# Patch embedding, relative-position attention and a sixteen-expert switch layer

A Trainium2 kernel in raw Bass, and a series of changes to it. Each change is traced through the code, then its result is given.

The kernel runs four phases in order: `prepare` builds weights and constants, `tower` embeds and attends, `place` turns the routing into slot indices, and `experts` applies one expert matrix per token. `tower` walks 48 groups of 384 tokens. In it PE multiplies, ACT rounds and exponentiates, DVE does sums and maxima, the pool engine normalises, and SP moves patches, position scores and results. Semaphores with counts that grow with the group number order the hand-overs, and SP sends the position scores through the DRAM scratch `io["shift"]` to shift them into `scores`. `store_normed` and `store_unrouted` write each token's 512 normalised columns, four copies of its gate reciprocal and its unrouted result to `io["rows"]`, and the result also to `io["out"]`. `experts` gathers 176 tiles of 128 slots through an 11-slot ring, computes the expert output, and scatters the finished rows to `io["out"]`.

## The inputs

The reference program's inputs, by name, type and shape:

~~~text
x: float32 [32, 3, 384, 384]
L0_tok_w: float32 [512, 768]
L0_tok_b: float32 [512]
L0_attn_Wqkv: float32 [1536, 512]
L0_attn_Wr: float32 [512, 512]
L0_attn_Wo: float32 [512, 512]
L0_attn_ln_gamma: float32 [512]
L0_attn_ln_beta: float32 [512]
L0_attn_r_w_bias: float32 [8, 64]
L0_attn_r_r_bias: float32 [8, 64]
L0_ffn_switch_w: float32 [16, 512]
L0_ffn_switch_b: float32 [16]
L0_ffn_expert_w: float32 [16, 512, 512]
L0_ffn_expert_b: float32 [16, 512]
~~~

## The kernel

This version passes the check below. Parts that the changes do not touch are left out, as marked.

~~~python
from contextlib import ExitStack
import numpy as np
import concourse.bass as bass
from concourse import mybir
P = 128
IMAGES, CHANNELS, SIDE, PATCH = 32, 3, 384, 16
POSITIONS = (SIDE // PATCH) ** 2
QUADS = P // IMAGES
TILES = POSITIONS // QUADS
TPG = 3
GROUPS = TILES // TPG
GTOK = TPG * P
D = 512
DC = D // P
KC = CHANNELS * PATCH * PATCH // P
HEADS, DH = 8, 64
PAIRS = HEADS // 2
BLOCKS = 2 * TPG * PAIRS
EXPERTS = 16
TOKENS = IMAGES * POSITIONS
CAPACITY = int(1.2 * TOKENS / EXPERTS)
TPE = -(-CAPACITY // P)
SLOT_TILES = EXPERTS * TPE
DUMP = TOKENS
XROW = D + 4
ROW = XROW + D
EPS = 1e-5
PADDED = IMAGES + 1
BLOCK_STRIDE = P * PADDED
F32, F32R, BF16, I32 = mybir.dt.float32, mybir.dt.float32r, mybir.dt.bfloat16, mybir.dt.int32
ALU, ACT, AX = mybir.AluOpType, mybir.ActivationFunctionType, mybir.AxisListType
def wait(eng, sem, value):
    if not isinstance(value, int) or value > 0:
        eng.wait_ge(sem, value)
def hold_until(eng, waits, passed):
    for sem, value in waits:
        if not isinstance(value, int) or value > 0:
            eng.wait_ge(sem, value)
            eng.sem_inc(passed, 1)
def prepare(nc, io, sb):
    ctx = ExitStack()
    with ctx:
        def buf(name, shape, dt=F32):
            return ctx.enter_context(nc.sbuf_tensor(name, shape, dt))
        def sem(name):
            return ctx.enter_context(nc.semaphore(name))
        tok_raw = buf("tok_raw", [P, KC, D])
        qkv_raw = buf("qkv_raw", [P, DC, 3 * D])
        qkv_scaled = buf("qkv_scaled", [P, DC, 3 * D])
        out_raw = buf("out_raw", [P, DC, D])
        wr_raw = buf("wr_raw", [P, DC, D])
        sinusoid = buf("sinusoid", [P, DC, IMAGES])
        gamma = buf("gamma", [P, DC])
        beta = buf("beta", [P, DC])
        w_bias = buf("w_bias", [P, PAIRS])
        r_bias = buf("r_bias", [P, PAIRS])
        bias_gap = buf("bias_gap", [P, PAIRS])
        gap_cols = buf("gap_cols", [P, PAIRS, P])
        zeros = buf("zeros", [P, ROW])
        proj_ps = ctx.enter_context(nc.psum_tensor("proj_ps", [P, 2, D], F32))
        gap_ps = ctx.enter_context(nc.psum_tensor("gap_ps", [P, 2, D], F32))
        tok_in, qkv_in, out_in, small_in, wr_in = (sem(f"{n}_in") for n in ("tok", "qkv", "out", "small", "wr"))
        zeros_set, zeros_out, scaled, his, los = (sem(n) for n in ("zeros_set", "zeros_out", "scaled", "his", "los"))
        projected, rk_ready, gap_ready, gap_mm, prep_done, pt_zero = (
            sem(n) for n in ("projected", "rk_ready", "gap_ready", "gap_mm", "prep_done", "pt_zero"))
        block = ctx.enter_context(nc.Block())
        @block.sync
        def _(sp):
            sp.dma_start(tok_raw[:], io["tok_wT"]).then_inc(tok_in, 16)
            sp.dma_start(qkv_raw[:], io["qkv_wT"]).then_inc(qkv_in, 16)
            sp.dma_start(out_raw[:], io["out_wT"]).then_inc(out_in, 16)
            sp.dma_start(wr_raw[:], io["wr_wT"]).then_inc(wr_in, 16)
            sp.wait_ge(zeros_set, 1)
            sp.dma_start(io["shift"].rearrange("(p n) -> p n", p=P),
                         zeros[:, 0:BLOCKS * BLOCK_STRIDE // P]).then_inc(zeros_out, 16)
            sp.dma_start(io["rows"][DUMP:DUMP + P, :], zeros[:]).then_inc(zeros_out, 16)
            sp.wait_ge(zeros_out, 32)
        @block.scalar
# ... lines 79 to 93 left out
        def _(dve):
# ... lines 95 to 97 left out
            dve.wait_ge(prep_done, 1)
            dve.tensor_copy(gap_cols[:], bias_gap[:].unsqueeze(2).broadcast_to([P, PAIRS, P])).then_inc(gap_ready, 1)
            for c in range(KC):
                dve.wait_ge(his, c + 1)
# ... lines 102 to 115 left out
        def _(pool):
            pool.memset(sb["half"][:], -0.5).then_inc(pt_zero, 1)
            pool.memset(sb["probsT"][:], 0.0).then_inc(pt_zero, 1)
            pool.wait_ge(qkv_in, 16)
            pool.wait_ge(small_in, 160)
            for c in range(DC):
                pool.tensor_scalar(qkv_scaled[:, c, :], qkv_raw[:, c, :], gamma[:, c:c + 1], None, ALU.mult).then_inc(scaled, 1)
        @block.tensor
        def _(pe):
# ... lines 125 to 139 left out
            for par in range(2):
                rows = slice(par * DH, (par + 1) * DH)
                for n in range(PAIRS):
                    last = pe.matmul(gap_ps[:, par, n * IMAGES:(n + 1) * IMAGES], gap_cols[rows, n, :],
                                     sb["rk"][rows, n, :], start=True, stop=True)
            last.then_inc(gap_mm, 1)
def tower(nc, io, sb):
    ctx = ExitStack()
    with ctx:
        def buf(name, shape, dt=F32):
            return ctx.enter_context(nc.sbuf_tensor(name, shape, dt))
        def sem(name):
            return ctx.enter_context(nc.semaphore(name))
# ... lines 153 to 188 left out
        wide_ps = ctx.enter_context(nc.psum_tensor("wide_ps", [P, 2, D], F32))
        turn_ps = ctx.enter_context(nc.psum_tensor("turn_ps", [P, 2, D], F32))
        ac_ps = ctx.enter_context(nc.psum_tensor("ac_ps", [P, 2, D], F32))
        bd_ps = ctx.enter_context(nc.psum_tensor("bd_ps", [P, 2, D], F32))
# ... lines 193 to 203 left out
        def _(pe):
            def three(out, a_hi, a_lo, b_hi, b_lo, first, last):
                pe.matmul(out, a_hi, b_hi, start=first, stop=False)
                pe.matmul(out, a_hi, b_lo, start=False, stop=False)
                return pe.matmul(out, a_lo, b_hi, start=False, stop=last)
# ... lines 209 to 261 left out
            def position_scores(g):
                pe.wait_ge(s["qk_ready"], 2 * DC * g + DC)
                wait(pe, s["bd_ready"], g)
                for par in range(2):
                    rows = slice(par * DH, (par + 1) * DH)
# ... lines 267 to 272 left out
            def values(g):
                for t in range(TPG):
                    if t == 0:
                        wait(pe, s["h2_ready"], TPG * g)
                    elif t == 1:
                        wait(pe, s["logits_read"], g)
                    else:
                        pe.wait_ge(s["v_ready"], TPG * g + 1)
# ... lines 281 to 297 left out
            def attend(g, first):
                pe.wait_ge(s["v_ready"], TPG * g + TPG)
                pe.wait_ge(s["probsT_ready"], QUADS * g + QUADS)
                for c in range(DC):
                    if c >= 2:
# ... lines 303 to 328 left out
            def step(i, first, last):
                queries_keys(i)
                if not first:
                    gate(i - 1, False)
                position_scores(i)
                values(i)
                content_scores(i)
                if not last:
                    tokenize(i + 1, False)
                attend(i, first)
                if not last:
                    turn_u(i + 1, False)
                project(i, last)
# ... lines 342 to 349 left out
        def _(act):
            def patches_hi(g, t):
                act.wait_ge(x_loaded[t], 16 * g + 16)
                wait(act, s["tok_mm"], TPG * g - TPG + t + 1)
                act.activation(x_hi[:, t, :], x_raw[:, t, :], ACT.Copy).then_inc(s["x_his"], 1)
            def scale_u(g, first):
                act.wait_ge(s["coef_ready"], g + 1)
                if not first:
                    wait(act, s["gate_mm"], g - 1)
                for t in range(TPG):
                    act.activation(u[:, t, :], h[:, t, :], ACT.Identity, bias=coef[:, 3, t:t + 1],
                                   scale=coef[:, 2, t:t + 1]).then_inc(s["u_ready"], 1)
            def activations_hi(g):
                for c in range(DC):
                    act.wait_ge(s["uT_mm"], DC * g + c + 1)
                    act.activation(wT_hi[:, c, :], turn_ps[:, c % 2, 0:GTOK], ACT.Copy).then_inc(s["w_his"], 1)
            def query_key(g, e):
                act.wait_ge(s["qk_mm"], 2 * DC * g + e + 1)
                act.activation((qT if e < DC else kT)[:, e % DC, :], turn_ps[:, e % 2, 0:GTOK], ACT.Identity,
                               bias=sb["qkv_b"][:, e:e + 1]).then_inc(s["qk_ready"], 1)
            def normalise(g, t):
                if t == 0:
                    act.wait_ge(s["coef2_ready"], g + 1)
                    wait(act, s["xf_stored"], 16 * g)
                    wait(act, s["outd_ready"], TPG * g)
                act.activation(xf[:, t, 0:D], resid[:, t, :], ACT.Identity, bias=coef2[:, 1, t:t + 1],
                               scale=coef2[:, 0, t:t + 1]).then_inc(s["xf_ready"], 1)
            def xf_turned(g):
                for c in range(DC):
                    act.wait_ge(s["xfT_mm"], DC * g + c + 1)
                    act.activation(xfT[:, c, :], turn_ps[:, c % 2, 0:GTOK], ACT.Copy).then_inc(s["xfT_ready"], 1)
                act.wait_ge(s["gate_centred"], g + 1)
                act.activation(gate_exp[:], logits[:], ACT.Exp).then_inc(s["gate_exped"], 1)
            def values(g):
                for t in range(TPG):
                    act.wait_ge(s["v_mm"], TPG * g + t + 1)
                    act.activation(v[:, t, :], wide_ps[:, t % 2, :], ACT.Copy).then_inc(s["v_ready"], 1)
            def exponentials(g):
                act.wait_ge(s["centred"], g + 1)
                act.activation(scores[:], scores[:], ACT.Exp, scale=DH ** -0.5).then_inc(s["exped"], 1)
            def attention_hi(g, c):
                act.wait_ge(s["pv_mm"], DC * g + c + 1)
                act.activation(attnT_hi[:, c, :], turn_ps[:, c % 2, 0:GTOK], ACT.Identity,
                               bias=sb["qkv_b"][:, 2 * DC + c:2 * DC + c + 1]).then_inc(s["attn_his"], 1)
            def step(i, first, last):
                for e in range(DC):
                    query_key(i, e)
                    if not first and e < TPG:
                        normalise(i - 1, e)
                for e in range(DC, 2 * DC):
                    if not last and e < DC + TPG:
                        patches_hi(i + 1, e - DC)
                    query_key(i, e)
                if not first:
                    xf_turned(i - 1)
                values(i)
                exponentials(i)
                attention_hi(i, 0)
                attention_hi(i, 1)
                if not last:
                    scale_u(i + 1, False)
                attention_hi(i, 2)
                attention_hi(i, 3)
                if not last:
                    activations_hi(i + 1)
# ... lines 415 to 426 left out
        def _(dve):
            def patches_lo(g, t):
                dve.wait_ge(s["x_his"], TPG * g + t + 1)
                dve.tensor_sub(x_lo[:, t, :], x_raw[:, t, :], x_hi[:, t, :].bitcast(F32)).then_inc(s["x_los"], 1)
            def tokens(g, t):
                dve.wait_ge(s["tok_mm"], TPG * g + t + 1)
                if t == 0:
                    wait(dve, s["u_ready"], TPG * g)
                    wait(dve, s["resid_ready"], TPG * g)
                dve.tensor_add(h[:, t, :], wide_ps[:, (t + 1) % 2, :], sb["tok_b"][:]).then_inc(s["h_ready"], 1)
                dve.wait_ge(s["h_ready"], TPG * g + t + 1)
                dve.bn_stats(stats[:, t, :], h[:, t, :]).then_inc(s["stats_ready"], 1)
                if t == TPG - 1:
                    hold_until(dve, [(s["stats_ready"], 2 * TPG * g + TPG)], dve_passed)
                    for k in range(TPG):
                        dve.bn_aggr(mv[:, k, :], stats[:, k, :]).then_inc(s["stats_ready"], 1)
            def activations_lo(g):
                for c in range(DC):
                    dve.wait_ge(s["w_his"], DC * g + c + 1)
                    dve.tensor_sub(wT_lo[:, c, :], turn_ps[:, c % 2, 0:GTOK], wT_hi[:, c, :].bitcast(F32)).then_inc(s["w_los"], 1)
            def gate_logits(g):
                dve.wait_ge(s["gate_mm"], g + 1)
                dve.tensor_add(logits[:], wide_ps[:, 1, 0:TPG * EXPERTS].rearrange("p (t e) -> p t e", t=TPG),
                               sb["gate_b"][:].unsqueeze(1).broadcast_to([P, TPG, EXPERTS])).then_inc(s["logits_read"], 1)
                dve.wait_ge(s["logits_read"], g + 1)
                dve.reduce_max(gate_max[:], logits[:], AX.X).then_inc(s["gate_maxed"], 1)
                dve.wait_ge(s["gate_maxed"], g + 1)
                dve.tensor_sub(logits[:], logits[:], gate_max[:].unsqueeze(2).broadcast_to([P, TPG, EXPERTS])).then_inc(s["gate_centred"], 1)
            def gate_choice(g):
                dve.wait_ge(s["gate_centred"], g + 1)
                dve.tensor_scalar(cand[:], logits[:], 0.0, float(EXPERTS), ALU.is_lt, ALU.mult).then_inc(s["cand_a"], 1)
                dve.wait_ge(s["cand_a"], g + 1)
                dve.tensor_add(cand[:], cand[:], sb["expert_ids"][:].unsqueeze(1).broadcast_to([P, TPG, EXPERTS])).then_inc(s["cand_b"], 1)
                dve.wait_ge(s["gate_exped"], g + 1)
                dve.reduce_sum(gate_sum[:], gate_exp[:], AX.X).then_inc(s["gate_summed"], 1)
                dve.wait_ge(s["cand_b"], g + 1)
                dve.tensor_reduce(sb["route"][:, bass.ds(TPG * g, TPG)], cand[:], axis=AX.X, op=ALU.min)
                dve.wait_ge(s["gate_summed"], g + 1)
                dve.reciprocal(xf[:, :, D:XROW], gate_sum[:].unsqueeze(2).broadcast_to([P, TPG, XROW - D])).then_inc(s["gate_p"], 1)
                dve.wait_ge(s["gate_p"], g + 1)
                for t in range(TPG):
                    dve.scalar_tensor_tensor(out=resid[:, t, :], in0=xf[:, t, 0:D], scalar=xf[:, t, D:D + 1],
                                             in1=resid[:, t, :], op0=ALU.mult, op1=ALU.add).then_inc(s["outd_ready"], 1)
            def position_scores(g):
                dve.wait_ge(s["bd_mm"], g + 1)
                wait(dve, s["bd_stored"], 16 * g)
                for par in range(2):
                    ins = dve.tensor_add(bd[:, par, :, :, :].rearrange("p t n r -> p t (n r)"),
                                         bd_ps[:, par, 0:GTOK].rearrange("p (t m) -> p t m", t=TPG),
                                         sb["bd_const"][:, par, :, :].rearrange("p n r -> p (n r)").unsqueeze(1)
                                         .broadcast_to([P, TPG, PAIRS * IMAGES]))
                ins.then_inc(s["bd_ready"], 1)
            def scores_max(g):
                dve.wait_ge(s["ac_mm"], g + 1)
                dve.wait_ge(s["bd_shifted"], 16 * QUADS * g + 16 * QUADS)
                dve.tensor_add(scores5, ac_ps[:, :, 0:GTOK], scores5).then_inc(s["sum_ready"], 1)
                dve.wait_ge(s["sum_ready"], g + 1)
                dve.reduce_max(row_max[:], scores[:], AX.X).then_inc(s["max_ready"], 1)
            def scores_sum(g):
                dve.wait_ge(s["exped"], g + 1)
                dve.reduce_sum(row_sum[:], scores[:], AX.X).then_inc(s["rowsum_ready"], 1)
                dve.wait_ge(s["rowsum_ready"], g + 1)
                dve.reciprocal(row_inv[:], row_sum[:]).then_inc(s["inv_ready"], 1)
            def turn_probs(g):
                dve.wait_ge(s["probs_ready"], g + 1)
                wait(dve, s["pv_mm"], DC * g)
                for q in range(QUADS):
                    rows = slice(q * IMAGES, (q + 1) * IMAGES)
                    dve.transpose(probsT[rows, :, rows], scores[rows, :, :]).then_inc(s["probsT_ready"], 1)
            def attention_lo(g):
                for c in range(DC):
                    dve.wait_ge(s["attn_his"], DC * g + c + 1)
                    dve.scalar_tensor_tensor(out=attnT_lo[:, c, :], in0=turn_ps[:, c % 2, 0:GTOK],
                                             scalar=sb["qkv_b"][:, 2 * DC + c:2 * DC + c + 1],
                                             in1=attnT_hi[:, c, :].bitcast(F32), op0=ALU.add, op1=ALU.subtract
                                             ).then_inc(s["attn_los"], 1)
            def residual(g):
                for t in range(TPG):
# ... lines 505 to 509 left out
                    dve.bn_stats(stats2[:, t, :], resid[:, t, :]).then_inc(s["stats2_ready"], 1)
                hold_until(dve, [(s["stats2_ready"], 2 * TPG * g + TPG)], dve_passed)
                for t in range(TPG):
                    dve.bn_aggr(mv2[:, t, :], stats2[:, t, :]).then_inc(s["stats2_ready"], 1)
            def step(i, first, last):
                if not last:
                    for t in range(TPG):
                        patches_lo(i + 1, t)
                if not first:
                    gate_logits(i - 1)
                position_scores(i)
                if not first:
                    gate_choice(i - 1)
                scores_max(i)
                if not last:
                    tokens(i + 1, 0)
                scores_sum(i)
                if not last:
                    tokens(i + 1, 1)
                turn_probs(i)
                if not last:
                    tokens(i + 1, 2)
                attention_lo(i)
                if not last:
                    activations_lo(i + 1)
                residual(i)
# ... lines 536 to 547 left out
        def _(pool):
            def coefficients(g):
                var, mean = mv[:, :, 1], mv[:, :, 0]
                steps = [
                    lambda: pool.tensor_scalar(work[:, 0, :], var, EPS, None, ALU.add),
                    lambda: pool.tensor_tensor(work[:, 1, :], work[:, 0, :], sb["half"][:], ALU.pow),
                    lambda: pool.tensor_tensor(work[:, 2, :], var, work[:, 1, :], ALU.mult),
                    lambda: pool.tensor_tensor(work[:, 3, :], work[:, 2, :], work[:, 1, :], ALU.mult),
                    lambda: pool.tensor_scalar(work[:, 4, :], work[:, 3, :], EPS, None, ALU.add),
                    lambda: pool.tensor_tensor(work[:, 5, :], work[:, 4, :], sb["half"][:], ALU.pow),
                    lambda: pool.tensor_tensor(coef[:, 2, :], work[:, 1, :], work[:, 5, :], ALU.mult),
                    lambda: pool.tensor_scalar(work[:, 6, :], mean, -1.0, None, ALU.mult),
                    lambda: pool.tensor_tensor(coef[:, 3, :], work[:, 6, :], coef[:, 2, :], ALU.mult),
                    lambda: pool.tensor_tensor(coef[:, 1, :], work[:, 6, :], work[:, 1, :], ALU.mult),
                ]
                hold_until(pool, [(s["stats_ready"], 2 * TPG * g + 2 * TPG)], pool_passed)
                for n, op in enumerate(steps):
                    if n:
                        hold_until(pool, [(s["coef_work"], len(steps) * g + n)], pool_passed)
                    op().then_inc(s["coef_work"], 1)
                pool.tensor_scalar(coef[:, 0, :], work[:, 1, :], 1.0, None, ALU.add).then_inc(s["coef_ready"], 1)
            def coefficients2(g):
                hold_until(pool, [(s["stats2_ready"], 2 * TPG * g + 2 * TPG)], pool_passed)
                pool.tensor_scalar(work2[:, 0, :], mv2[:, :, 1], EPS, None, ALU.add).then_inc(s["coef2_work"], 1)
                pool.tensor_scalar(work2[:, 1, :], mv2[:, :, 0], -1.0, None, ALU.mult).then_inc(s["coef2_work"], 1)
                pool.wait_ge(s["coef2_work"], 3 * g + 2)
                pool.tensor_tensor(coef2[:, 0, :], work2[:, 0, :], sb["half"][:], ALU.pow).then_inc(s["coef2_work"], 1)
                pool.wait_ge(s["coef2_work"], 3 * g + 3)
                pool.tensor_tensor(coef2[:, 1, :], work2[:, 1, :], coef2[:, 0, :], ALU.mult).then_inc(s["coef2_ready"], 1)
            def residual(g):
                hold_until(pool, [(s["coef_ready"], g + 1), (s["outd_stored"], 32 * g)], pool_passed)
                for t in range(TPG):
                    pool.tensor_scalar(resid[:, t, :], h[:, t, :], coef[:, 0, t:t + 1], coef[:, 1, t:t + 1],
                                       ALU.mult, ALU.add).then_inc(s["resid_ready"], 1)
            def centre(g):
                pool.wait_ge(s["max_ready"], g + 1)
                pool.tensor_sub(scores[:], scores[:], row_max[:].unsqueeze(2).broadcast_to([P, BLOCKS, IMAGES])).then_inc(s["centred"], 1)
            def probabilities(g):
                pool.wait_ge(s["inv_ready"], g + 1)
                pool.tensor_mul(scores[:], scores[:], row_inv[:].unsqueeze(2).broadcast_to([P, BLOCKS, IMAGES])).then_inc(s["probs_ready"], 1)
            def step(i, first, last):
                if not first:
                    coefficients2(i - 1)
                residual(i)
                centre(i)
                probabilities(i)
                if not last:
                    coefficients(i + 1)
            coefficients(0)
            step(0, True, False)
            with pool.Fori(1, GROUPS - 1) as i:
                step(i, False, False)
            step(GROUPS - 1, False, True)
            coefficients2(GROUPS - 1)
        @block.sync
        def _(sp):
            shift_in = io["shift"].rearrange("(k p r) -> p k r", k=BLOCKS, r=PADDED)[:, :, 1:PADDED]
            def load_patches(g, t):
                if not isinstance(g, int) or g > 0:
                    hold_until(sp, [(s["x_los"], TPG * g - TPG + t + 1)], sp_passed)
                sp.dma_start(x_raw[:, t, :], io["patches"][bass.ds(TPG * g + t, 1), :, :].rearrange("a p n -> p (a n)")
                             ).then_inc(x_loaded[t], 16)
            def store_normed(g):
                hold_until(sp, [(s["gate_p"], g + 1)], sp_passed)
                sp.dma_start(io["rows"][bass.ds(GTOK * g, GTOK), 0:XROW].rearrange("(t p) n -> p t n", p=P),
                             xf[:]).then_inc(s["xf_stored"], 16)
            def store_unrouted(g):
                hold_until(sp, [(s["outd_ready"], TPG * g + TPG)], sp_passed)
                sp.dma_start(io["out"][bass.ds(GTOK * g, GTOK), :].rearrange("(t p) n -> p t n", p=P),
                             resid[:]).then_inc(s["outd_stored"], 16)
                sp.dma_start(io["rows"][bass.ds(GTOK * g, GTOK), XROW:ROW].rearrange("(t p) n -> p t n", p=P),
                             resid[:]).then_inc(s["outd_stored"], 16)
            def shift(g):
                hold_until(sp, [(s["bd_ready"], g + 1)], sp_passed)
                sp.dma_start(shift_in, bd[:].rearrange("p a t n r -> p (a t n) r")).then_inc(s["bd_stored"], 16)
                hold_until(sp, [(s["bd_stored"], 16 * g + 16)], sp_passed)
                for q in range(QUADS):
                    src = io["shift"].rearrange("(k q m) -> k q m", k=BLOCKS, q=QUADS)[:, q, IMAGES:]
                    sp.dma_start(scores[q * IMAGES:(q + 1) * IMAGES, :, :],
                                 src.rearrange("k (i j) -> i k j", j=IMAGES)).then_inc(s["bd_shifted"], 16)
            def step(i, first, load):
                if load:
                    for t in range(TPG):
                        load_patches(i + 2, t)
                shift(i)
                if not first:
                    store_normed(i - 1)
                    store_unrouted(i - 1)
            for g in range(2):
                for t in range(TPG):
                    load_patches(g, t)
            step(0, True, True)
            with sp.Fori(1, GROUPS - 2) as i:
                step(i, False, True)
            step(GROUPS - 2, False, False)
            step(GROUPS - 1, False, False)
            store_normed(GROUPS - 1)
            store_unrouted(GROUPS - 1)
            sp.wait_ge(s["xf_stored"], 16 * GROUPS)
            sp.wait_ge(s["outd_stored"], 32 * GROUPS)
def place(nc, io, sb):
    ctx = ExitStack()
    with ctx:
        def buf(name, shape, dt=F32):
            return ctx.enter_context(nc.sbuf_tensor(name, shape, dt))
        def sem(name):
            return ctx.enter_context(nc.semaphore(name))
# ... lines 655 to 671 left out
        RING = 4
# ... lines 673 to 676 left out
        base_ps = ctx.enter_context(nc.psum_tensor("base_ps", [P, D], F32))
        table_ps = ctx.enter_context(nc.psum_tensor("table_ps", [P, D], F32))
        consts_in, chain, total_ready, base_mm, hot, table_mm = (
            sem(n) for n in ("consts_in", "chain", "total_ready", "base_mm", "hot", "table_mm"))
        block = ctx.enter_context(nc.Block())
        @block.sync
        def _(sp):
            for dst, src in ((earlier, "earlier"), (slot_ids, "slot_ids"), (lane_ids, "lane_ids"),
                             (tile_no, "tile_no"), (lane_no, "lane_no")):
                sp.dma_start(dst[:], io[src]).then_inc(consts_in, 16)
# ... lines 687 to 691 left out
            def add(tile, ring, first, last):
                pe.wait_ge(hot, tile + 1)
                pe.matmul(table_ps[:, 0:2 * SLOT_TILES], lane_hot[:, ring, :],
                          slot_hot[:, ring, :, :].rearrange("p a n -> p (a n)"), start=first, stop=last
                          ).then_inc(table_mm, 1)
# ... lines 697 to 704 left out
        def _(dve):
            done = [0]
            def link(ins):
                done[0] += 1
                ins.then_inc(chain, 1)
                dve.wait_ge(chain, done[0])
            link(dve.tensor_tensor(chosen[:], sb["route"][:].unsqueeze(1).broadcast_to([P, EXPERTS, TILES]),
                                   sb["expert_ids"][:].unsqueeze(2).broadcast_to([P, EXPERTS, TILES]), ALU.is_equal))
            link(dve.memset(resets[:], 1.0))
            link(dve.memset(resets[:, :, 0:1], 0.0))
            link(dve.tensor_tensor_scan(counts[:].rearrange("p e t -> p (e t)"), resets[:].rearrange("p e t -> p (e t)"),
                                        chosen[:].rearrange("p e t -> p (e t)"), 0.0, ALU.mult, ALU.add))
            dve.tensor_copy(totals[:].unsqueeze(2), counts[:, :, TILES - 1:TILES]).then_inc(total_ready, 1)
            dve.wait_ge(base_mm, 1)
            link(dve.tensor_copy(before[:], base_ps[:, 0:EXPERTS]))
            link(dve.tensor_add(counts[:], counts[:], before[:].unsqueeze(2).broadcast_to([P, EXPERTS, TILES])))
            link(dve.tensor_mul(counts[:], counts[:], chosen[:]))
            link(dve.reduce_sum(pos[:], counts[:].rearrange("p e t -> p t e"), AX.X))
            link(dve.tensor_scalar(pos[:], pos[:], -1.0, None, ALU.add))
            link(dve.tensor_copy(pos_i[:], pos[:]))
            link(dve.tensor_scalar(hi_i[:], pos_i[:], 7, None, ALU.arith_shift_right))
# ... lines 726 to 733 left out
            def one_hot(tile, ring, first):
                if not first:
                    dve.wait_ge(table_mm, tile - RING + 1)
                col = bass.ds(tile, 1)
                dve.tensor_scalar(lane_hot[:, ring, :], lane_ids[:], slot_lane[:, col], None, ALU.is_equal)
                dve.tensor_scalar(slot_hot[:, ring, 0, :], slot_ids[:], slot_tile[:, col], tile_no[:, col],
                                  ALU.is_equal, ALU.mult)
                dve.tensor_scalar(slot_hot[:, ring, 1, :], slot_ids[:], slot_tile[:, col], lane_no[:],
                                  ALU.is_equal, ALU.mult).then_inc(hot, 1)
# ... lines 743 to 755 left out
def experts(nc, io, sb):
    ctx = ExitStack()
    with ctx:
        def buf(name, shape, dt=F32):
            return ctx.enter_context(nc.sbuf_tensor(name, shape, dt))
        def sem(name):
            return ctx.enter_context(nc.semaphore(name))
        RING = TPE
        AHEAD = RING // 2
        PAIR = 2 * TPE
        STEPS = EXPERTS // 2
# ... lines 767 to 774 left out
        turn = ctx.enter_context(nc.psum_tensor("turn", [P, 2, D], F32))
        prod = ctx.enter_context(nc.psum_tensor("prod", [P, 2, D], F32))
# ... lines 777 to 801 left out
        def _(act):
            def split(i, half, c):
                if c == 0:
                    act.wait_ge(w_in[half], 32 * i + 32)
                    wait(act, y_mm, PAIR * i - PAIR + TPE * (half + 1))
                act.activation(w_hi[:, half, c, :], w_raw[:, half, c, :], ACT.Copy).then_inc(w_his, 1)
            def rows_hi(i, k):
                act.wait_ge(xT_mm, PAIR * i + k + 1)
                act.activation(xT_hi[:, k % 2, :], turn[:, k % 2, :], ACT.Copy).then_inc(xT_his, 1)
            def step(i, last):
                for k in range(PAIR):
                    rows_hi(i, k)
                    if 2 <= k < 2 + DC:
                        split(i, 1, k - 2)
                    elif TPE + 2 <= k < TPE + 2 + DC and not last:
                        split(i + 1, 0, k - TPE - 2)
# ... lines 818 to 824 left out
        def _(dve):
            def split(i, half, c):
                dve.wait_ge(w_his, DC * (2 * i + half) + c + 1)
                dve.tensor_sub(w_lo[:, half, c, :], w_raw[:, half, c, :], w_hi[:, half, c, :].bitcast(F32)).then_inc(w_los, 1)
            def rows_lo(i, k):
                dve.wait_ge(xT_his, PAIR * i + k + 1)
                dve.tensor_sub(xT_lo[:, k % 2, :], turn[:, k % 2, :], xT_hi[:, k % 2, :].bitcast(F32)).then_inc(xT_los, 1)
            def finish(i, k):
                n, row = PAIR * i + k, rows[:, k % RING, :]
                dve.wait_ge(y_mm, n + 1)
                gap = prod[:, k % 2, :]
                dve.tensor_sub(row[:, 0:D], bias[:, k // TPE, :], row[:, 0:D]).then_inc(y_gap, 1)
                dve.wait_ge(y_gap, n + 1)
                dve.tensor_add(row[:, 0:D], gap, row[:, 0:D]).then_inc(y_biased, 1)
                dve.wait_ge(y_biased, n + 1)
                dve.scalar_tensor_tensor(out=row[:, XROW:ROW], in0=row[:, 0:D], scalar=row[:, D:D + 1],
                                         in1=row[:, XROW:ROW], op0=ALU.mult, op1=ALU.add).then_inc(result_ready, 1)
            def step(i, last):
                for k in range(PAIR):
                    if k + 1 < PAIR:
                        rows_lo(i, k + 1)
                    elif not last:
                        rows_lo(i + 1, 0)
                    finish(i, k)
                    if 2 <= k < 2 + DC:
                        split(i, 1, k - 2)
                    elif TPE + 2 <= k < TPE + 2 + DC and not last:
                        split(i + 1, 0, k - TPE - 2)
# ... lines 853 to 860 left out
        def _(pe):
            def turn_rows(i, k):
                pe.wait_ge(gathered[k % RING], 16 * (2 * i + k // RING) + 16)
                wait(pe, xT_los, PAIR * i + k - 1)
                for c in range(DC):
                    last = pe.transpose(turn[:, k % 2, c * P:(c + 1) * P], rows[:, k % RING, c * P:(c + 1) * P], ident[:])
                last.then_inc(xT_mm, 1)
            def multiply(i, k):
# ... lines 869 to 871 left out
                pe.wait_ge(xT_los, PAIR * i + k + 1)
                wait(pe, y_biased, PAIR * i + k - 1)
                for c in range(DC):
                    hi, lo = (x[:, k % 2, c * P:(c + 1) * P] for x in (xT_hi, xT_lo))
                    pe.matmul(prod[:, k % 2, :], hi, w_hi[:, half, c, :], start=c == 0, stop=False)
                    pe.matmul(prod[:, k % 2, :], hi, w_lo[:, half, c, :], start=False, stop=False)
                    last = pe.matmul(prod[:, k % 2, :], lo, w_hi[:, half, c, :], start=False, stop=c == DC - 1)
                last.then_inc(y_mm, 1)
            def step(i, last):
                for k in range(PAIR):
                    if k + 1 < PAIR:
                        turn_rows(i, k + 1)
                    elif not last:
                        turn_rows(i + 1, 0)
                    multiply(i, k)
            turn_rows(0, 0)
            step(0, False)
            with pe.Fori(1, STEPS - 1) as i:
                step(i, False)
            step(STEPS - 1, True)
        @block.gpsimd
        def _(pool):
            def gather(i, k):
                slot = k % RING
                hold_until(pool, [(scattered[slot], 16 * (2 * i + k // RING))], passed)
                pool.tensor_copy(now[:, slot:slot + 1], sb["index"][:, bass.ds(PAIR * i + k, 1)]).then_inc(index_now, 1)
                hold_until(pool, [(index_now, PAIR * i + k + 1)], passed)
                pool.indirect_dma_start(rows[:, slot, :], None, io["rows"],
                                        bass.IndirectOffsetOnAxis(ap=now[:, slot:slot + 1], axis=0)).then_inc(gathered[slot], 16)
            def scatter(i, k):
                slot = k % RING
                hold_until(pool, [(result_ready, PAIR * i + k + 1)], passed)
                pool.indirect_dma_start(io["out"], bass.IndirectOffsetOnAxis(ap=now[:, slot:slot + 1], axis=0),
                                        rows[:, slot, XROW:ROW], None, bounds_check=TOKENS - 1, oob_is_err=False
                                        ).then_inc(scattered[slot], 16)
            def step(i, last):
                for k in range(PAIR):
                    if k + AHEAD < PAIR or not last:
                        gather(i, k + AHEAD)
                    scatter(i, k)
            for k in range(AHEAD):
                gather(0, k)
            step(0, False)
            with pool.Fori(1, STEPS - 1) as i:
                step(i, False)
            step(STEPS - 1, True)
            for slot in range(RING):
                pool.wait_ge(scattered[slot], 16 * 2 * STEPS)
def build(nc, io):
    with ExitStack() as whole:
        sb = {}
        def hold(ctx, name, shape, dt=F32):
            sb[name] = ctx.enter_context(nc.sbuf_tensor(f"{name}_sb", shape, dt))
        hold(whole, "ident", [P, P])
        hold(whole, "expert_ids", [P, EXPERTS])
        hold(whole, "route", [P, TILES])
        hold(whole, "index", [P, SLOT_TILES], I32)
        with ExitStack() as first:
            for name, cols in (("tok", D * KC), ("qkv", 3 * D * DC), ("out", D * DC)):
                chunks = KC if name == "tok" else DC
                hold(first, f"{name}_hi", [P, chunks, cols // chunks], F32R)
                hold(first, f"{name}_lo", [P, chunks, cols // chunks], F32R)
            hold(first, "rk", [P, PAIRS, IMAGES])
            hold(first, "bd_const", [P, 2, PAIRS, IMAGES])
            hold(first, "qkv_b", [P, 3 * DC])
            hold(first, "tok_b", [P, D])
            hold(first, "gate_wT", [P, DC, EXPERTS])
            hold(first, "gate_b", [P, EXPERTS])
            hold(first, "half", [P, TPG])
            hold(first, "probsT", [P, BLOCKS, P])
            prepare(nc, io, sb)
            tower(nc, io, sb)
        place(nc, io, sb)
        experts(nc, io, sb)
def constants():
    import ml_dtypes
    f32, bf16 = np.float32, ml_dtypes.bfloat16
    lane = np.arange(P)
    image, quad = lane % IMAGES, lane // IMAGES
    order = image * QUADS + quad
    place_in = np.arange(IMAGES - 1, -1, -1, dtype=f32)
    inv = (1.0 / np.power(f32(10000.0), np.arange(0, D, 2, dtype=f32) / f32(D))).astype(f32)
    angle = place_in[:, None] * inv[None, :]
    sinusoid = np.concatenate([np.sin(angle), np.cos(angle)], axis=-1).astype(f32)
    spread = lambda row, dt: np.ascontiguousarray(np.broadcast_to(row, (P, len(row)))).astype(dt)
    return {
        "ident": np.eye(P, dtype=f32),
        "sinusoid": np.ascontiguousarray(sinusoid.T.reshape(DC, P, IMAGES).transpose(1, 0, 2)),
        "expert_ids": spread(np.arange(EXPERTS), f32),
        "earlier": (order[:, None] < order[None, :]).astype(f32),
        "slot_ids": spread(np.arange(SLOT_TILES), bf16),
        "lane_ids": spread(lane, bf16),
        "tile_no": spread(np.arange(1, TILES + 1), f32),
        "lane_no": lane.astype(f32)[:, None],
    }
def kernel(**inputs):
    import concourse.bacc as bacc
    from concourse.bass_utils import run_bass_kernel_spmd
    a = {k: np.asarray(v) for k, v in inputs.items()}
    n = SIDE // PATCH
    x = a["x"].reshape(IMAGES, CHANNELS, n, PATCH, n, PATCH).transpose(2, 4, 1, 3, 5, 0)
    x = x.reshape(QUADS, TILES, KC, P, IMAGES).transpose(1, 3, 2, 0, 4).reshape(TILES, P, KC * P)
    def chunked(w):
        out, inn = w.shape
        return np.ascontiguousarray(w.T.reshape(inn // P, P, out).transpose(1, 0, 2))
    def spread(row):
        return np.ascontiguousarray(np.broadcast_to(row, (P, row.size)))
    def columns(row):
        return np.ascontiguousarray(row.reshape(-1, P).T)
    arrays = {
        "patches": np.ascontiguousarray(x),
        "tok_wT": chunked(a["L0_tok_w"]),
        "tok_b": spread(a["L0_tok_b"]),
        "qkv_wT": chunked(a["L0_attn_Wqkv"]),
        "wr_wT": chunked(a["L0_attn_Wr"]),
        "out_wT": chunked(a["L0_attn_Wo"]),
        "gamma": columns(a["L0_attn_ln_gamma"]),
        "beta": columns(a["L0_attn_ln_beta"]),
        "r_w_bias": columns(a["L0_attn_r_w_bias"]),
        "r_r_bias": columns(a["L0_attn_r_r_bias"]),
        "gate_wT": chunked(a["L0_ffn_switch_w"]),
        "gate_b": spread(a["L0_ffn_switch_b"]),
        "expert_wT": np.ascontiguousarray(a["L0_ffn_expert_w"].transpose(0, 2, 1).reshape(EXPERTS, DC, P, D).transpose(0, 2, 1, 3)),
        "expert_b": a["L0_ffn_expert_b"],
        **constants(),
    }
    nc = bacc.Bacc("TRN2", target_bir_lowering=False, num_devices=1)
    io = {k: nc.dram_tensor(f"in_{k}", v.shape, mybir.dt.from_np(v.dtype), kind="ExternalInput").ap() for k, v in arrays.items()}
    io["out"] = nc.dram_tensor("out_rows", (TOKENS, D), F32, kind="ExternalOutput").ap()
    io["rows"] = nc.dram_tensor("token_rows", (TOKENS + P, ROW), F32, kind="Internal").ap()
    io["shift"] = nc.dram_tensor("shift_scratch", (BLOCKS * BLOCK_STRIDE,), F32, kind="Internal").ap()
    build(nc, io)
    done = run_bass_kernel_spmd(nc, [{f"in_{k}": v for k, v in arrays.items()}], core_ids=[0])
    out = np.asarray(done.results[0]["out_rows"])
    return out.reshape(TILES, QUADS, IMAGES, D).transpose(2, 1, 0, 3).reshape(IMAGES, POSITIONS, D)
~~~

## The check

Each version is built for the chip and then run in the instruction-level simulator with its race detector on. The run must end, and the outputs must be finite and agree with the reference within bounds. A version can fail by a data race (a PSUM bank conflict among them), a semaphore race, a deadlock, NaN or inf, wrong values, a read of memory that it has not written, or a refusal by the build. The simulator fills memory that was never written with NaN and refuses most reads of bytes that still belong to an earlier tile.

## Change 1, to the kernel above

~~~diff
--- before.py
+++ after.py
@@ -902,8 +902,7 @@
                 slot = k % RING
                 hold_until(pool, [(result_ready, PAIR * i + k + 1)], passed)
                 pool.indirect_dma_start(io["out"], bass.IndirectOffsetOnAxis(ap=now[:, slot:slot + 1], axis=0),
-                                        rows[:, slot, XROW:ROW], None, bounds_check=TOKENS - 1, oob_is_err=False
-                                        ).then_inc(scattered[slot], 16)
+                                        rows[:, slot, XROW:ROW], None).then_inc(scattered[slot], 16)
             def step(i, last):
                 for k in range(PAIR):
                     if k + AHEAD < PAIR or not last:
@@ -997,10 +996,10 @@
     }
     nc = bacc.Bacc("TRN2", target_bir_lowering=False, num_devices=1)
     io = {k: nc.dram_tensor(f"in_{k}", v.shape, mybir.dt.from_np(v.dtype), kind="ExternalInput").ap() for k, v in arrays.items()}
-    io["out"] = nc.dram_tensor("out_rows", (TOKENS, D), F32, kind="ExternalOutput").ap()
+    io["out"] = nc.dram_tensor("out_rows", (TOKENS + P, D), F32, kind="ExternalOutput").ap()
     io["rows"] = nc.dram_tensor("token_rows", (TOKENS + P, ROW), F32, kind="Internal").ap()
     io["shift"] = nc.dram_tensor("shift_scratch", (BLOCKS * BLOCK_STRIDE,), F32, kind="Internal").ap()
     build(nc, io)
     done = run_bass_kernel_spmd(nc, [{f"in_{k}": v for k, v in arrays.items()}], core_ids=[0])
-    out = np.asarray(done.results[0]["out_rows"])
+    out = np.asarray(done.results[0]["out_rows"])[:TOKENS]
     return out.reshape(TILES, QUADS, IMAGES, D).transpose(2, 1, 0, 3).reshape(IMAGES, POSITIONS, D)
~~~

The change drops `bounds_check` and `oob_is_err` from the scatter in `experts`, lengthens `out_rows` by `P` rows, and slices the result to `TOKENS` rows on the host. Two things are to be checked: whether every index in `now` addresses a row below `TOKENS + P`, and whether no two scatters that can be in flight together write the same row of `io["out"]`.

`gather` and `scatter` take row numbers from the same column, `now[:, slot:slot + 1]`. The gather reads `io["rows"]`, which has TOKENS + P = 18560 rows, with no `bounds_check` argument. `out_rows` now has 18560 rows too, so every index lands inside it.

There are 176 x 128 = 22528 slots for 18432 tokens. Slots without a token point at the 128 rows from `DUMP` that `prepare` zeroes, and the scatter now writes those rows. The mean load is 18432 / 16 = 1152, so some expert holds no more than that and its last two tiles, 256 slots, are wholly empty. They share the 128 rows.

Before `scatter(i, k)` the pool runs `gather(i, k + AHEAD)`, which with `AHEAD` 5 and `RING` 11 waits for the scatter six tiles back. The scatter one tile back is still unawaited on its `scattered[slot]`. DMAs on one queue need not finish their writes in order, so both write one row of `out_rows` unordered: a data race. On a chip only rows that the host slices off would be affected.

Verdict: it fails with a data race.

Result: the version failed with a data race.

~~~text
RaceCondition: Single-core race (core 0)
WRITE(out_rows) without proper synchronization with prior op WRITE(out_rows) that updates scattered7 to 32, but this WRITE only waited on scattered7 >= 16. Both are SDMA packets (numbered per (queue, engine) ring, over the whole run, in the order their producers registered them): prior is packet #42 on SWDGE queue 0 (qPoolDynamic) engine 1; current is packet #44 on SWDGE queue 0 (qPoolDynamic) engine 1: same ring (engine 1), but no packet from #42 up to (not including) #44 carries DMB or WB, and a bit on the later packet itself orders nothing before it. Remedy: DMB or WB on the earlier packet  [cut]
[cut]
~~~

## Change 2, to the kernel above

~~~diff
--- before.py
+++ after.py
@@ -618,9 +618,11 @@
                 sp.dma_start(io["rows"][bass.ds(GTOK * g, GTOK), XROW:ROW].rearrange("(t p) n -> p t n", p=P),
                              resid[:]).then_inc(s["outd_stored"], 16)
             def shift(g):
-                hold_until(sp, [(s["bd_ready"], g + 1)], sp_passed)
+                sp.wait_ge(s["bd_ready"], g + 1)
+                wait(sp, s["bd_shifted"], 16 * QUADS * g)
                 sp.dma_start(shift_in, bd[:].rearrange("p a t n r -> p (a t n) r")).then_inc(s["bd_stored"], 16)
-                hold_until(sp, [(s["bd_stored"], 16 * g + 16)], sp_passed)
+                sp.wait_ge(s["bd_stored"], 16 * g + 16)
+                wait(sp, s["probsT_ready"], QUADS * g)
                 for q in range(QUADS):
                     src = io["shift"].rearrange("(k q m) -> k q m", k=BLOCKS, q=QUADS)[:, q, IMAGES:]
                     sp.dma_start(scores[q * IMAGES:(q + 1) * IMAGES, :, :],
~~~

The change replaces both `hold_until` calls in `shift` with plain waits that leave `sp_passed` alone, and adds waits on `bd_shifted` and `probsT_ready`. Two things are to be checked: whether each DMA in `shift` stays ordered after its waits without the `sp_passed` increments, and whether the counts awaited on `bd_shifted` and `probsT_ready` are reachable from work issued before `shift(g)`.

The waits on `bd_ready` and `bd_shifted` stand directly in front of the store on SP, and those on `bd_stored` and `probsT_ready` in front of the four loads. The Trainium skill's page "DMA: Bandwidth & Descriptors" says that a wait is made on the issuing sequencer before dispatch, so each DMA follows its waits. The dropped `sem_inc` was SP's own, made after its wait had passed, and carried no event from another engine.

Each `shift` adds 4 x 16 = 64 to `bd_shifted`, so 64g is the sum over groups 0 to g - 1. `turn_probs` adds 4 per group, so 4g is the sum for `probsT_ready`. DVE reaches `position_scores(g)` in `step(g)`, after `scores_max(g - 1)` has waited for 64(g - 1) + 64 = 64g and after the transposes of `turn_probs(g - 1)` have been issued with their waits met. Hence `bd_ready` at g + 1 already implies that both counts arrive without more work from SP. At g = 0 `wait` skips the zero values.

Verdict: it passes the check.

Result: the version passed the check.

## Change 3, to the kernel above

~~~diff
--- before.py
+++ after.py
@@ -462,7 +462,7 @@
                 dve.wait_ge(s["cand_b"], g + 1)
                 dve.tensor_reduce(sb["route"][:, bass.ds(TPG * g, TPG)], cand[:], axis=AX.X, op=ALU.min)
                 dve.wait_ge(s["gate_summed"], g + 1)
-                dve.reciprocal(xf[:, :, D:XROW], gate_sum[:].unsqueeze(2).broadcast_to([P, TPG, XROW - D])).then_inc(s["gate_p"], 1)
+                dve.reciprocal(xf[:, :, D:D + 1], gate_sum[:].unsqueeze(2)).then_inc(s["gate_p"], 1)
                 dve.wait_ge(s["gate_p"], g + 1)
                 for t in range(TPG):
                     dve.scalar_tensor_tensor(out=resid[:, t, :], in0=xf[:, t, 0:D], scalar=xf[:, t, D:D + 1],
@@ -618,9 +618,9 @@
                 sp.dma_start(io["rows"][bass.ds(GTOK * g, GTOK), XROW:ROW].rearrange("(t p) n -> p t n", p=P),
                              resid[:]).then_inc(s["outd_stored"], 16)
             def shift(g):
-                hold_until(sp, [(s["bd_ready"], g + 1)], sp_passed)
+                hold_until(sp, [(s["bd_ready"], g + 1), (s["bd_shifted"], 16 * QUADS * g)], sp_passed)
                 sp.dma_start(shift_in, bd[:].rearrange("p a t n r -> p (a t n) r")).then_inc(s["bd_stored"], 16)
-                hold_until(sp, [(s["bd_stored"], 16 * g + 16)], sp_passed)
+                hold_until(sp, [(s["bd_stored"], 16 * g + 16), (s["probsT_ready"], QUADS * g)], sp_passed)
                 for q in range(QUADS):
                     src = io["shift"].rearrange("(k q m) -> k q m", k=BLOCKS, q=QUADS)[:, q, IMAGES:]
                     sp.dma_start(scores[q * IMAGES:(q + 1) * IMAGES, :, :],
@@ -902,8 +902,7 @@
                 slot = k % RING
                 hold_until(pool, [(result_ready, PAIR * i + k + 1)], passed)
                 pool.indirect_dma_start(io["out"], bass.IndirectOffsetOnAxis(ap=now[:, slot:slot + 1], axis=0),
-                                        rows[:, slot, XROW:ROW], None, bounds_check=TOKENS - 1, oob_is_err=False
-                                        ).then_inc(scattered[slot], 16)
+                                        rows[:, slot, XROW:ROW], None).then_inc(scattered[slot], 16)
             def step(i, last):
                 for k in range(PAIR):
                     if k + AHEAD < PAIR or not last:
@@ -997,10 +996,10 @@
     }
     nc = bacc.Bacc("TRN2", target_bir_lowering=False, num_devices=1)
     io = {k: nc.dram_tensor(f"in_{k}", v.shape, mybir.dt.from_np(v.dtype), kind="ExternalInput").ap() for k, v in arrays.items()}
-    io["out"] = nc.dram_tensor("out_rows", (TOKENS, D), F32, kind="ExternalOutput").ap()
+    io["out"] = nc.dram_tensor("out_rows", (TOKENS + P, D), F32, kind="ExternalOutput").ap()
     io["rows"] = nc.dram_tensor("token_rows", (TOKENS + P, ROW), F32, kind="Internal").ap()
     io["shift"] = nc.dram_tensor("shift_scratch", (BLOCKS * BLOCK_STRIDE,), F32, kind="Internal").ap()
     build(nc, io)
     done = run_bass_kernel_spmd(nc, [{f"in_{k}": v for k, v in arrays.items()}], core_ids=[0])
-    out = np.asarray(done.results[0]["out_rows"])
+    out = np.asarray(done.results[0]["out_rows"])[:TOKENS]
     return out.reshape(TILES, QUADS, IMAGES, D).transpose(2, 1, 0, 3).reshape(IMAGES, POSITIONS, D)
~~~

The change narrows the reciprocal to one column of `xf`, adds two waits in `shift`, removes the scatter's bounds check, and lengthens `out_rows` by `P` rows. Two things are to be checked: whether every column of `xf` that `store_normed` reads has been written, and whether scatters in flight together through different slots write disjoint rows of `io["out"]`.

`store_normed` sends `xf[:]` to columns `0:XROW` of `io["rows"]`, 516 columns per token. `normalise` on ACT writes `xf[:, t, 0:D]`, columns 0 to 511. The reciprocal now writes `xf[:, :, D:D + 1]`, column 512 alone. Columns 513 to 515 of all three tiles are left without a writer, and they occupy space allocated after `prepare` released its own buffers. In SP's `step(1)`, `store_normed(0)` passes `gate_p` >= 1 and reads those columns, bytes that `tower` never wrote. The run stops there. On a chip the columns are padding: `finish` reads `0:D`, `D:D + 1` and `XROW:ROW`, so no result would change.

The scatter holds a second fault. Without the bounds check, empty slots write the 128 rows from `DUMP`. An expert with no more than the mean of 1152 tokens leaves its last two tiles empty, and before a scatter the pool has awaited earlier scatters only up to the one six tiles back, so those two are unordered. `build` calls `tower` before `experts`, so the read of `xf` is met first.

Verdict: it reads memory that it has not written, or goes out of bounds.

Result: the version read memory that it had not written, or went out of bounds.

~~~text
RuntimeError: Attempt to read data for sbuf tensor xf (id: 43) accessed memory that's potentially conflicting with
  - qkv_scaled (line 44, 
~~~

## Change 4, to the kernel above

~~~diff
--- before.py
+++ after.py
@@ -34,9 +34,8 @@
         eng.wait_ge(sem, value)
 def hold_until(eng, waits, passed):
     for sem, value in waits:
-        if not isinstance(value, int) or value > 0:
-            eng.wait_ge(sem, value)
-            eng.sem_inc(passed, 1)
+        wait(eng, sem, value)
+    eng.sem_inc(passed, 1)
 def prepare(nc, io, sb):
     ctx = ExitStack()
     with ctx:
~~~

The change makes `hold_until` perform all its waits first and then increment `passed` once, even when every wait is skipped. Two things are to be checked: whether no wait depends on the number of increments that `passed`, `sp_passed`, `dve_passed` or `pool_passed` receives, and whether a single increment orders the `resid` writes of the pool's `residual` after both `coef_ready` and `outd_stored`.

Inside `hold_until`, `passed` occurs only in `eng.sem_inc(passed, 1)`, and no printed wait names any of the four semaphores. The waits name the semaphores in the list, such as `coef_work` or `index_now`, which `then_inc` raises on the producing instructions. The totals do change: from group 1 on, `pool_passed` receives 12 increments per group where it received 13, and the first 11 gathers in `experts`, whose `scattered` value is 0, now add one each, so the pool's calls add 528 to `passed` where they added 517. Awaited values such as `PAIR * i + k + 1` are computed from loop indices and stay the same.

In the pool's `residual` the list is `coef_ready` at g + 1 and `outd_stored` at 32g. Both waits precede the increment and the three `tensor_scalar` instructions on the same in-order queue, so the writes to `resid` pass both. `coefficients(g)` brings `coef_ready` to g + 1. The two DMAs of each `store_unrouted` add 16 apiece, so 32g means that every store of groups 0 to g - 1 has finished reading `resid`. At g = 0 `wait` skips the zero and no store precedes.

Verdict: it passes the check.

Result: the version passed the check.

## Change 5, to the kernel above

~~~diff
--- before.py
+++ after.py
@@ -618,9 +618,9 @@
                 sp.dma_start(io["rows"][bass.ds(GTOK * g, GTOK), XROW:ROW].rearrange("(t p) n -> p t n", p=P),
                              resid[:]).then_inc(s["outd_stored"], 16)
             def shift(g):
-                hold_until(sp, [(s["bd_ready"], g + 1)], sp_passed)
+                hold_until(sp, [(s["bd_ready"], g + 1), (s["bd_shifted"], 16 * QUADS * g)], sp_passed)
                 sp.dma_start(shift_in, bd[:].rearrange("p a t n r -> p (a t n) r")).then_inc(s["bd_stored"], 16)
-                hold_until(sp, [(s["bd_stored"], 16 * g + 16)], sp_passed)
+                hold_until(sp, [(s["bd_stored"], 16 * g + 16), (s["probsT_ready"], QUADS * g)], sp_passed)
                 for q in range(QUADS):
                     src = io["shift"].rearrange("(k q m) -> k q m", k=BLOCKS, q=QUADS)[:, q, IMAGES:]
                     sp.dma_start(scores[q * IMAGES:(q + 1) * IMAGES, :, :],
~~~

The change adds a wait on `bd_shifted` before the store in `shift` and a wait on `probsT_ready` before the loads into `scores`, both through `hold_until`. Two things are to be checked: whether both awaited counts are reachable without anything SP issues after `shift(g)`, and whether the loads into `scores` start only after `turn_probs(g - 1)` has finished reading it.

`shift(0)` to `shift(g - 1)` issue 4g loads of 16 each, so `bd_shifted` comes to 64g from DMAs that SP issued earlier. `turn_probs` gives `probsT_ready` 4 per group, so 4g needs `turn_probs(g - 1)`. SP has first to see `bd_ready` >= g + 1, which `position_scores(g)` raises in DVE's `step(g)`. By then DVE, an in-order queue, has gone through `step(g - 1)`: `scores_max(g - 1)` has waited for `bd_shifted` >= 64g, and the four transposes have been issued with `probs_ready` and `pv_mm` met. Both counts arrive without later work from SP. At g = 0 `hold_until` skips both values.

The transposes read `scores[rows, :, :]`, one quarter of the partitions each, after the pool's `probabilities(g - 1)` has written the final values. An increment attached to an engine instruction fires when that instruction completes. A count of 4g therefore means that all four quarters have been read, and only then does SP issue the loads that overwrite `scores`. Likewise the store into `io["shift"]` follows the last load from it.

Verdict: it passes the check.

Result: the version passed the check.

## Change 6, on top of change 4

~~~diff
--- before.py
+++ after.py
@@ -461,7 +461,7 @@
                 dve.wait_ge(s["cand_b"], g + 1)
                 dve.tensor_reduce(sb["route"][:, bass.ds(TPG * g, TPG)], cand[:], axis=AX.X, op=ALU.min)
                 dve.wait_ge(s["gate_summed"], g + 1)
-                dve.reciprocal(xf[:, :, D:XROW], gate_sum[:].unsqueeze(2).broadcast_to([P, TPG, XROW - D])).then_inc(s["gate_p"], 1)
+                dve.reciprocal(xf[:, :, D:D + 1], gate_sum[:].unsqueeze(2)).then_inc(s["gate_p"], 1)
                 dve.wait_ge(s["gate_p"], g + 1)
                 for t in range(TPG):
                     dve.scalar_tensor_tensor(out=resid[:, t, :], in0=xf[:, t, 0:D], scalar=xf[:, t, D:D + 1],
@@ -617,9 +617,9 @@
                 sp.dma_start(io["rows"][bass.ds(GTOK * g, GTOK), XROW:ROW].rearrange("(t p) n -> p t n", p=P),
                              resid[:]).then_inc(s["outd_stored"], 16)
             def shift(g):
-                hold_until(sp, [(s["bd_ready"], g + 1)], sp_passed)
+                hold_until(sp, [(s["bd_ready"], g + 1), (s["bd_shifted"], 16 * QUADS * g)], sp_passed)
                 sp.dma_start(shift_in, bd[:].rearrange("p a t n r -> p (a t n) r")).then_inc(s["bd_stored"], 16)
-                hold_until(sp, [(s["bd_stored"], 16 * g + 16)], sp_passed)
+                hold_until(sp, [(s["bd_stored"], 16 * g + 16), (s["probsT_ready"], QUADS * g)], sp_passed)
                 for q in range(QUADS):
                     src = io["shift"].rearrange("(k q m) -> k q m", k=BLOCKS, q=QUADS)[:, q, IMAGES:]
                     sp.dma_start(scores[q * IMAGES:(q + 1) * IMAGES, :, :],
@@ -996,10 +996,10 @@
     }
     nc = bacc.Bacc("TRN2", target_bir_lowering=False, num_devices=1)
     io = {k: nc.dram_tensor(f"in_{k}", v.shape, mybir.dt.from_np(v.dtype), kind="ExternalInput").ap() for k, v in arrays.items()}
-    io["out"] = nc.dram_tensor("out_rows", (TOKENS, D), F32, kind="ExternalOutput").ap()
+    io["out"] = nc.dram_tensor("out_rows", (TOKENS + P, D), F32, kind="ExternalOutput").ap()
     io["rows"] = nc.dram_tensor("token_rows", (TOKENS + P, ROW), F32, kind="Internal").ap()
     io["shift"] = nc.dram_tensor("shift_scratch", (BLOCKS * BLOCK_STRIDE,), F32, kind="Internal").ap()
     build(nc, io)
     done = run_bass_kernel_spmd(nc, [{f"in_{k}": v for k, v in arrays.items()}], core_ids=[0])
-    out = np.asarray(done.results[0]["out_rows"])
+    out = np.asarray(done.results[0]["out_rows"])[:TOKENS]
     return out.reshape(TILES, QUADS, IMAGES, D).transpose(2, 1, 0, 3).reshape(IMAGES, POSITIONS, D)
~~~

The change narrows the reciprocal to column `D` of `xf`, adds waits on `bd_shifted` and `probsT_ready` in `shift`, and lengthens `out_rows` by `P` rows that the host slices off. Two things are to be checked: whether the awaited counts in `shift` are reachable from work issued before it, and whether all of `xf` that `store_normed` sends has been written.

In the version it starts from, `hold_until` makes all its waits and then one increment, and `wait` skips a literal zero, so `shift(0)` is not held by the new entries. For later groups 64g on `bd_shifted` is 4 loads x 16 x g from earlier calls of `shift`, and 4g on `probsT_ready` is four transposes in each earlier `turn_probs`. DVE has issued those transposes before `position_scores(g)` raises `bd_ready` to g + 1, which SP awaits first. Both counts are reachable.

`store_normed` sends `xf[:]`, 516 columns per token, to `io["rows"]`. `normalise` writes columns 0 to 511 and the reciprocal now writes only column `D`, 512. Columns 513 to 515 have no writer, and `xf` is allocated after `prepare` has released its buffers. SP's `step(1)` calls `store_normed(0)`, which passes `gate_p` >= 1 and reads the three columns in each of three tiles: bytes that `tower` has not written. On a chip nothing would change, since `finish` uses only `0:D`, `D:D + 1` and `XROW:ROW`; the simulator refuses the read.

Verdict: it reads memory that it has not written, or goes out of bounds.

Result: the version read memory that it had not written, or went out of bounds.

~~~text
RuntimeError: Attempt to read data for sbuf tensor xf (id: 43) accessed memory that's potentially conflicting with
  - qkv_scaled (line 43, 
~~~
